# A change to a kernel

A Trainium2 kernel in Tile for eight cores. Each change is traced through the code before it is run; then its result is given, and at the end why.

## The inputs

From the reference program:

~~~python
kernel_name = 'mk_seq_postln_d1_jaxref_r2_bc0283'
_drawn_inputs = setup_float32
def setup_float32(seed: int=0):
    np.random.seed(seed)
    _w = jnp.asarray
    def _L0_attn_setup():
        import jax, jax.numpy as jnp
        import numpy as np
        import math
        HIDDEN = 512
        N_HEADS = 16
        HEAD = HIDDEN // N_HEADS
        key = jax.random.key(0)
        k1, k2, k3 = jax.random.split(key, 3)
        encodings = jax.random.normal(k1, (2, 1024, HIDDEN), dtype=jnp.float32)
        W_attn = jax.random.normal(k2, (HIDDEN, 3 * HIDDEN), dtype=jnp.float32) * 0.02
        b_attn = jnp.zeros((3 * HIDDEN,), dtype=jnp.float32)
        W_out = jax.random.normal(k3, (HIDDEN, HIDDEN), dtype=jnp.float32) * 0.02
        b_out = jnp.zeros((HIDDEN,), dtype=jnp.float32)
        return {'encodings': encodings, 'W_attn': W_attn, 'b_attn': b_attn, 'W_out': W_out, 'b_out': b_out}
    _L0_attn_in = _L0_attn_setup()
    def _L0_ffn_setup():
        import jax, jax.numpy as jnp
        import numpy as np
        CAPACITY_FACTOR = 0.5
        key = jax.random.key(0)
        ks = jax.random.split(key, 5)
        B, S, D, F = (4, 2048, 512, 2048)
        scale_in = 1.0 / np.sqrt(D)
        scale_ff = 1.0 / np.sqrt(F)
        return {'hidden_states': jax.random.normal(ks[0], (B, S, D), dtype=jnp.float32), 'w_router': jax.random.normal(ks[1], (D,), dtype=jnp.float32) * scale_in, 'W1': jax.random.normal(ks[2], (D, F), dtype=jnp.float32) * scale_in, 'b1': jnp.zeros((F,), dtype=jnp.float32), 'W2': jax.random.normal(ks[3], (F, D), dtype=jnp.float32) * scale_ff, 'b2': jnp.zeros((D,), dtype=jnp.float32)}
    _L0_ffn_in = _L0_ffn_setup()
    _d = {'L0_attn_encodings': _L0_attn_in['encodings'], 'L0_attn_W_attn': _L0_attn_in['W_attn'], 'L0_attn_b_attn': _L0_attn_in['b_attn'], 'L0_attn_W_out': _L0_attn_in['W_out'], 'L0_attn_b_out': _L0_attn_in['b_out'], 'L0_ffn_w_router': _L0_ffn_in['w_router'], 'L0_ffn_W1': _L0_ffn_in['W1'], 'L0_ffn_b1': _L0_ffn_in['b1'], 'L0_ffn_W2': _L0_ffn_in['W2'], 'L0_ffn_b2': _L0_ffn_in['b2']}
    _x0 = _d['L0_attn_encodings']
    _d['L0_attn_encodings'] = jax.random.normal(jax.random.fold_in(jax.random.key(0), 1), (8, 1024, 512), dtype=_x0.dtype)
    del _x0
    return _d
def setup_float32(seed=0):
    import zlib
    import numpy as np
    out = dict(_drawn_inputs(seed))
    spreads = {'L0_attn_b_attn': (0.0, 0.1),
     'L0_attn_b_out': (0.0, 0.1),
     'L0_ffn_b1': (0.0, 0.513),
     'L0_ffn_b2': (0.0, 0.358)}
    factors = {'L0_attn_W_attn': 2.955}
    for name, (base, spread) in spreads.items():
        noise = np.random.default_rng([zlib.crc32(name.encode()), seed]).standard_normal(out[name].shape)
        drawn = base * np.exp(spread * noise) if base else spread * noise
        out[name] = jnp.asarray(drawn.astype(out[name].dtype))
    for name, factor in factors.items():
        out[name] = (out[name] * factor).astype(out[name].dtype)
    return out
def setup_inputs():
    return {k: jnp.asarray(v).astype(jnp.bfloat16) for k, v in setup_float32(0).items()}
~~~

## The kernel

This version passes the check below.

~~~python
import math
from collections import deque
from contextlib import ExitStack
from concourse import bass, mybir
from concourse.libnrt import CoreAddress, get_dma_mask_from_physical, logical_to_physical_core_id
BF = mybir.dt.bfloat16
F32 = mybir.dt.float32
F16 = mybir.dt.float16
I32 = mybir.dt.int32
U32 = mybir.dt.uint32
AF = mybir.ActivationFunctionType
ALU = mybir.AluOpType
AX = mybir.AxisListType
ENG = mybir.EngineType
P = 128
B, S, D, F = 8, 1024, 512, 2048
H, HD = 16, 32
KD = D // P
NT = S // P
CW = 256
NCH = S // CW
FT = F // P
KSEL = S // 2
NW = KSEL // P
NE = 6
SURE = KSEL - (NT - NE) * P
EPS = 1e-5
WIN = {1: [(0, 64), (64, 192), (192, 320), (320, 448)], 2: [(448, 576), (576, 704)],
       3: [(704, 832), (832, 960), (960, 1024)]}
XR = D + 4
def input_shard_spec():
    return {"L0_attn_encodings": (("core_a", "core_b", "hbm"), None, None)}
def route(arm):
    r = arm.logical % 8
    root = logical_to_physical_core_id(arm.logical - r, arm.node_id_4)
    to = CoreAddress.from_physical(root)
    return r, dict(pid=to.pnc, routing_id=to.rid,
                   dma_engine_mask=get_dma_mask_from_physical(arm.pa.phys, root))
def arrivals(arm):
    root = logical_to_physical_core_id(arm.logical, arm.node_id_4)
    return sum(get_dma_mask_from_physical(
        logical_to_physical_core_id(arm.logical + r, arm.node_id_4), root).bit_count() for r in range(1, 8))
def kernel(tc, ins, outs):
    nc = tc.nc
    x = ins["L0_attn_encodings"]
    wa, ba = ins["L0_attn_W_attn"], ins["L0_attn_b_attn"]
    wo, bo = ins["L0_attn_W_out"], ins["L0_attn_b_out"]
    wr = ins["L0_ffn_w_router"]
    w1, b1 = ins["L0_ffn_W1"], ins["L0_ffn_b1"]
    w2, b2 = ins["L0_ffn_W2"], ins["L0_ffn_b2"]
    out = outs[0]
    groups = [list(range(8))]
    fin = {w: nc.dram_tensor(f"fin{w}", [S, D], BF) for w in WIN}
    x1d = nc.dram_tensor("x1d", [S, D], BF)
    es = ExitStack()
    cst = es.enter_context(tc.sbuf_pool(name="cst", bufs=1))
    wrk = es.enter_context(tc.sbuf_pool(name="wrk", bufs=2))
    psS = es.enter_context(tc.psum_pool(name="psS", bufs=3))
    psA = es.enter_context(tc.psum_pool(name="psA", bufs=1))
    psF = es.enter_context(tc.psum_pool(name="psF", bufs=1))
    es_att = ExitStack()
    att = es_att.enter_context(tc.sbuf_pool(name="att", bufs=1))
    es_ep = ExitStack()
    ep = es_ep.enter_context(tc.sbuf_pool(name="ep", bufs=12))
    def sc(name, shape, dt):
        return cst.tile(shape, dt, name=name)
    def sa(name, shape, dt):
        return att.tile(shape, dt, name=name)
    xn = sa("xn", [P, NT, D], BF)
    xT = sa("xT", [P, KD, S], BF)
    Wa = sa("Wa", [P, KD, 3 * D], BF)
    x1b = sc("x1b", [P, NT, D], BF)
    Wo = sc("Wo", [P, KD, D], BF)
    W1 = sc("W1", [P, KD, F], BF)
    W2 = sc("W2", [P, FT, D], BF)
    QK = sa("QK", [P, 2, KD, S], BF)
    V = sa("V", [P, NT, H, HD + 1], BF)
    xv = x[0].rearrange("(t p) d -> p t d", p=P)
    wav = wa[:, :].rearrange("(k p) n -> p k n", p=P)
    brow = sc("brow", [32, P], BF)
    warm = sc("warm", [P, 512], BF)
    nc.vector.memset(warm[:], 0.0)
    def load_wa(n0):
        nc.sync.dma_start(out=Wa[:, :, n0:n0 + CW], in_=wav[:, :, n0:n0 + CW])
    nc.sync.dma_start(out=xn[:, 0:2, :], in_=xv[:, 0:2, :])
    load_wa(0)
    load_wa(D)
    nc.scalar.dma_start(out=brow[0:12, :], in_=ba[:].rearrange("(r c) -> r c", c=P))
    nc.scalar.dma_start(out=brow[12:28, :], in_=b1[:].rearrange("(r c) -> r c", c=P))
    nc.scalar.dma_start(out=brow[28:32, :], in_=wr[:].rearrange("(r c) -> r c", c=P))
    for n0 in (CW, D + CW, 2 * D, 2 * D + CW):
        load_wa(n0)
    nc.sync.dma_start(out=xn[:, 2:4, :], in_=xv[:, 2:4, :])
    nc.sync.dma_start(out=xn[:, 4:8, :], in_=xv[:, 4:8, :])
    nc.sync.dma_start(out=Wo[:], in_=wo[:, :].rearrange("(k p) n -> p k n", p=P))
    wrb = sc("wrb", [P, D], BF)
    nc.sync.dma_start(out=wrb[:], in_=wr[:].partition_broadcast(P))
    bob = sc("bob", [P, D], BF)
    nc.sync.dma_start(out=bob[:], in_=bo[:].partition_broadcast(P))
    b2b = sc("b2b", [P, D], BF)
    nc.sync.dma_start(out=b2b[:], in_=b2[:].partition_broadcast(P))
    nc.sync.dma_start(out=W1[:], in_=w1[:, :].rearrange("(k p) n -> p k n", p=P))
    nc.sync.dma_start(out=W2[:], in_=w2[:, :].rearrange("(k p) n -> p k n", p=P))
    idb = sc("idb", [P, P], BF)
    nc.vector.memset(idb[:], 1.0)
    nc.gpsimd.affine_select(out=idb[:], in_=idb[:], pattern=[[1, P]], compare_op=ALU.is_equal,
                            fill=0.0, base=0, channel_multiplier=-1)
    idf = sc("idf", [P, P], F32)
    nc.vector.tensor_copy(idf[:], idb[:])
    tri = sc("tri", [P, P], BF)
    nc.vector.memset(tri[:], 1.0)
    nc.gpsimd.affine_select(out=tri[:], in_=tri[:], pattern=[[1, P]], compare_op=ALU.is_gt,
                            fill=0.0, base=0, channel_multiplier=-1)
    e0 = sc("e0", [P, P], BF)
    nc.vector.memset(e0[:], 0.0)
    nc.vector.memset(e0[0:1, :], 1.0)
    bhl = sc("bhl", [P, 2, D], BF)
    ones = sc("ones", [P, P], BF)
    nc.vector.memset(ones[:], 1.0)
    nc.vector.memset(V[:, :, :, HD:HD + 1], 1.0)
    iof = wrk.tile([P, KSEL], F32, name="iof", tag="xr")
    nc.gpsimd.iota(iof[:], pattern=[[1, KSEL]], base=0, channel_multiplier=0,
                   allow_small_or_imprecise_dtypes=True)
    ioh = sc("ioh", [P, KSEL], F16)
    nc.vector.tensor_scalar(ioh[:], iof[:], -1024.0, None, ALU.add)
    mhalf = sc("mhalf", [P, 2], F32)
    nc.vector.memset(mhalf[:], -0.5)
    pay = sc("pay", [P, NT, 4], BF)
    pidx = sc("pidx", [P, NT, 2], F32)
    nc.gpsimd.iota(pidx[:, :, 0], pattern=[[1, NT]], base=0, channel_multiplier=0,
                   allow_small_or_imprecise_dtypes=True)
    nc.gpsimd.iota(pidx[:, :, 1], pattern=[[0, NT]], base=0, channel_multiplier=1,
                   allow_small_or_imprecise_dtypes=True)
    nc.vector.tensor_copy(pay[:, :, 0:2], pidx[:])
    nwsum = sc("nwsum", [P, 1], F32)
    cb = sc("cb", [P, 1], F32)
    wow = sc("wow", [P, KD], F32)
    wow3 = sc("wow3", [P, KD, 3], BF)
    bias = sc("bias", [P, D], F32)
    bT = sc("bT", [P, 32], F32)
    bTb = sc("bTb", [P, 32], BF)
    R = sc("R", [P, NT, H], F32)
    s_col = sc("s_col", [P, NT], F32)
    C = sc("C", [P, NT, CW], BF)
    cnt = sc("cnt", [P, NT], F32)
    rank = sc("rank", [P, NT], F32)
    PM = sc("PM", [P, NT, KSEL], BF)
    selc = sc("selc", [P, NT], BF)
    nc.vector.memset(selc[:], 0.0)
    place = sc("place", [P, NT], F16)
    gt = sc("gt", [P, NT], F32)
    info = {}
    for w in range(NW):
        info[w] = (sc(f"gate{w}", [P, 1], F32), sc(f"idx{w}", [P, 1], I32), sc(f"xs{w}", [P, D], BF),
                   sc(f"xsT{w}", [P, KD, P], BF))
    turn = [0, True]
    def bank(shape, dt, name):
        turn[0] ^= 1
        if turn[0] and turn[1]:
            return psA.tile(shape, dt, name=name, tag="a")
        return psF.tile(shape, dt, name=name, tag="f")
    def load_xT(t):
        pt = bank([P, 2, KD, P], BF, "ptx")
        for i in range(2):
            for d in range(KD):
                nc.tensor.transpose(pt[:, i, d, :], xn[:, t + i, d * P:(d + 1) * P], idb[:])
        for i in range(2):
            nc.vector.tensor_copy(xT[:, :, (t + i) * P:(t + i + 1) * P], pt[:, i, :, :])
    def qk_mm(ps, g, c0):
        for which in range(2):
            for d in range(KD):
                nc.tensor.matmul(ps[:, which * CW:(which + 1) * CW],
                                 Wa[:, d, which * D + g * P: which * D + (g + 1) * P],
                                 xT[:, d, c0:c0 + CW], start=(d == 0), stop=(d == KD - 1))
    def qk_out(ps, g, c0):
        nc.vector.tensor_tensor(QK[:, :, g, c0:c0 + CW], ps.rearrange("p (w c) -> p w c", w=2),
                                bT[:, g:g + 5:4].unsqueeze(2).to_broadcast([P, 2, CW]), ALU.add)
    def qk(g, j):
        ps = bank([P, 512], F32, "psqm")
        qk_mm(ps[:], g, j * CW)
        qk_out(ps[:], g, j * CW)
    def v_mm(ps, t):
        for d in range(KD):
            nc.tensor.matmul(ps, xT[:, d, t * P:(t + 1) * P], Wa[:, d, 2 * D:3 * D],
                             start=(d == 0), stop=(d == KD - 1))
    def vproj(t):
        ps = bank([P, 512], F32, "psv")
        v_mm(ps[:], t)
        nc.vector.tensor_copy(V[:, t, :, 0:HD], ps[:].rearrange("p (h e) -> p h e", h=H))
    def qk2(gp, j):
        ps = psS.tile([P, 2, 512], F32, name="psq", tag="s")
        for b in range(2):
            qk_mm(ps[:, b, :], 2 * gp + b, j * CW)
        qk_out(ps[:, 0, :], 2 * gp, j * CW)
        qk_out(ps[:, 1, :], 2 * gp + 1, j * CW)
    def v2(t):
        ps = psS.tile([P, 2, 512], F32, name="psv2", tag="s")
        for b in range(2):
            v_mm(ps[:, b, :], t + b)
        for b in range(2):
            nc.vector.tensor_copy(V[:, t + b, :, 0:HD], ps[:, b, :].rearrange("p (h e) -> p h e", h=H))
    scale = 1.0 / math.sqrt(HD)
    E = {}
    def score_unit(j, g, u):
        c0 = j * CW
        diag = u == j
        st = [psS.tile([P, 2, 512], F32, name=f"ps{a}", tag="s") for a in range(2)]
        for kk in range(2):
            kt = 2 * u + kk
            q0 = P if (diag and kk) else 0
            w = CW - q0
            for h in range(4):
                hs = slice(HD * h, HD * (h + 1))
                nc.tensor.matmul(st[h // 2][:, h % 2, kk * CW: kk * CW + w],
                                 QK[hs, 1, g, kt * P:(kt + 1) * P], QK[hs, 0, g, c0 + q0:c0 + CW],
                                 start=True, stop=True)
        n = 384 if diag else 512
        for a in range(2):
            e = ep.tile([P, 2, 512], BF, name="e", tag="e")
            nc.scalar.activation(e[:, :, 0:n], st[a][:, :, 0:n], AF.Exp, scale=scale)
            if diag:
                m = e[:, :, :].rearrange("p h (b c) -> p h b c", c=CW)[:, :, :, 0:P]
                nc.gpsimd.affine_select(out=m, in_=m, pattern=[[0, 2], [0, 2], [1, P]],
                                        compare_op=ALU.is_ge, fill=0.0, base=0, channel_multiplier=-1)
            E[j, g, u, a] = e
    AV = {}
    def av_group(j, g, part=None):
        us = [j] + list(range(j))
        if part != 1:
            AV[j, g] = bank([P, 2, 4, HD + 1], F32, "av")
        av = AV[j, g]
        todo = [(u, kk, qi, h) for u in us for kk in range(2) for h in range(4) for qi in range(2)
                if not (u == j and kk == 1 and qi == 0)]
        for i, (u, kk, qi, h) in enumerate(todo):
            if part is not None and (part == 1) != (u == us[-1]):
                continue
            off = CW if (u == j and kk == 1) else kk * CW + qi * P
            nc.tensor.matmul(av[:, qi, h, :], E[j, g, u, h // 2][:, h % 2, off:off + P],
                             V[:, 2 * u + kk, 4 * g + h, :], start=(i == 0),
                             stop=(i == len(todo) - 1), skip_group_check=True)
        if part == 0:
            return
        rl = R[:, 2 * j:2 * j + 2, 4 * g:4 * g + 4]
        nc.vector.reciprocal(rl, av[:, :, :, HD])
        nc.vector.tensor_tensor(
            on[j][:, :, g * P:(g + 1) * P].rearrange("p q (h e) -> p q h e", h=4), av[:, :, :, 0:HD],
            rl.unsqueeze(3).to_broadcast([P, 2, 4, HD]), ALU.mult)
    on, OT, rs, mv, sr = {}, {}, {}, {}, {}
    def o_transpose(j, g0=0, g1=KD):
        pt = bank([P, g1 - g0, 2, P], BF, "pto")
        for g in range(g0, g1):
            for qi in range(2):
                nc.tensor.transpose(pt[:, g - g0, qi, :], on[j][:, qi, g * P:(g + 1) * P], idb[:])
        nc.vector.tensor_copy(OT[j][:, g0:g1, :].rearrange("p g c -> p (g c)"),
                              pt[:].rearrange("p g q c -> p (g q c)"))
    xrs = {}
    def resid(j):
        for t in (2 * j, 2 * j + 1):
            xrs[t] = wrk.tile([P, D], F32, name="xr", tag="xr")
            nc.gpsimd.tensor_tensor(xrs[t][:], xn[:, t, :], bias[:], ALU.add)
    def out_proj(j, qi):
        if qi == 0:
            mv[j] = wrk.tile([P, 2, 2], F32, name="mv", tag="mv")
        t = 2 * j + qi
        ps = bank([P, 512], F32, "pso")
        xr = xrs[t]
        for g in range(KD):
            nc.tensor.matmul(ps[:], OT[j][:, g, qi * P:(qi + 1) * P], Wo[:, g, :],
                             start=(g == 0), stop=(g == KD - 1))
        r = wrk.tile([P, D], F32, name="r", tag="r", bufs=4)
        rs[j, qi] = r[:]
        nc.vector.tensor_tensor(r[:], ps[:], xr[:], ALU.add)
        st = wrk.tile([P, 6], F32, name="st", tag="st")
        nc.vector.bn_stats(st[:], r[:])
        nc.vector.bn_aggr(mv[j][:, qi, :], st[:])
    def res_begin(ps, t):
        nc.tensor.matmul(ps, idb[:], xn[:, t, :], start=True, stop=False)
        for i in range(2):
            nc.tensor.matmul(ps, e0[:], bhl[:, i, :], start=False, stop=False)
    def res_end(j, qi, ps):
        for g in range(KD):
            nc.tensor.matmul(ps, OT[j][:, g, qi * P:(qi + 1) * P], Wo[:, g, :],
                             start=False, stop=(g == KD - 1))
        rs[j, qi] = ps
    def res_stats(j):
        mv[j] = wrk.tile([P, 2, 2], F32, name="mv", tag="mv")
        for qi in range(2):
            st = wrk.tile([P, 6], F32, name="st", tag="st")
            nc.vector.bn_stats(st[:], rs[j, qi])
            nc.vector.bn_aggr(mv[j][:, qi, :], st[:])
    def raw_mm(j, ps):
        for qi in range(2):
            t = 2 * j + qi
            for g in range(KD):
                nc.tensor.matmul(ps[:, qi, 0:3], OT[j][:, g, qi * P:(qi + 1) * P], wow3[:, g, :],
                                 start=(g == 0), stop=(g == KD - 1))
            for d in range(KD):
                nc.tensor.matmul(ps[:, qi, 3:4], xT[:, d, t * P:(t + 1) * P], bTb[:, 28 + d:29 + d],
                                 start=(d == 0), stop=(d == KD - 1))
    def raw_out(j, ps):
        sr[j] = wrk.tile([P, 2], F32, name="sr", tag="sr")
        nc.vector.reduce_sum(sr[j][:], ps[:], axis=AX.X)
    def raw_scores(j):
        ps = bank([P, 2, 4], F32, "pss")
        raw_mm(j, ps)
        raw_out(j, ps)
    last = {}
    def last_rows():
        for qi in range(2):
            res_begin(last["r"][:, qi, :], NT - 2 + qi)
        for qi in range(2):
            res_end(NCH - 1, qi, last["r"][:, qi, :])
        raw_mm(NCH - 1, last["s"])
    def keep(t0, t1, src):
        for t in range(t0, t1):
            for w in WIN:
                a, b = max(t * P, WIN[w][0][0]) - t * P, min(t * P + P, WIN[w][-1][1]) - t * P
                if a < b:
                    nc.sync.dma_start(out=fin[w][t * P + a:t * P + b, :], in_=src[a:b, t - t0, :])
    x1r = x1d[:, :].rearrange("(t p) d -> p t d", p=P)
    rstd_, nb_ = {}, {}
    def norm_a(j):
        mean, var = mv[j][:, :, 0], mv[j][:, :, 1]
        t1 = wrk.tile([P, 2], F32, name="t1", tag="t1")
        rstd_[j] = wrk.tile([P, 2], F32, name="rstd", tag="rstd")
        nb_[j] = wrk.tile([P, 2], F32, name="nb", tag="nb")
        nc.vector.tensor_scalar(t1[:], var, EPS, None, ALU.add)
        nc.gpsimd.tensor_tensor(rstd_[j][:], t1[:], mhalf[:], ALU.pow)
        nc.vector.scalar_tensor_tensor(nb_[j][:], mean, nwsum[:], sr[j][:], ALU.mult, ALU.add)
    def norm_s(j):
        nc.vector.scalar_tensor_tensor(s_col[:, 2 * j:2 * j + 2], nb_[j][:], cb[:], rstd_[j][:], ALU.add, ALU.mult)
    def norm_b(j, act):
        mean, var, rstd = mv[j][:, :, 0], mv[j][:, :, 1], rstd_[j]
        a = wrk.tile([P, 2], F32, name="a", tag="a")
        t2 = wrk.tile([P, 2], F32, name="t2", tag="t2")
        nm = wrk.tile([P, 2], F32, name="nm", tag="nm")
        nb1 = wrk.tile([P, 2], F32, name="nb1", tag="nb1")
        nb2 = wrk.tile([P, 2], F32, name="nb2", tag="nb2")
        base = wrk.tile([P, 2, D], BF, name="base", tag="base")
        if act:
            nc.gpsimd.tensor_scalar(nm[:], mean, -1.0, None, ALU.mult)
            nc.gpsimd.tensor_tensor(nb1[:], nm[:], rstd[:], ALU.mult)
            for qi in range(2):
                nc.scalar.activation(x1b[:, 2 * j + qi, :], rs[j, qi], AF.Identity,
                                     bias=nb1[:, qi:qi + 1], scale=rstd[:, qi:qi + 1])
        else:
            for qi in range(2):
                nc.vector.tensor_scalar(x1b[:, 2 * j + qi, :], rs[j, qi], mean[:, qi:qi + 1],
                                        rstd[:, qi:qi + 1], ALU.subtract, ALU.mult)
            nc.gpsimd.tensor_scalar(nm[:], mean, -1.0, None, ALU.mult)
        nc.sync.dma_start(out=x1r[:, 2 * j:2 * j + 2, :], in_=x1b[:, 2 * j:2 * j + 2, :])
        nc.gpsimd.tensor_tensor(t2[:], rstd[:], rstd[:], ALU.mult)
        nc.gpsimd.tensor_tensor(t2[:], t2[:], var, ALU.mult)
        nc.gpsimd.tensor_scalar(t2[:], t2[:], EPS / 4, None, ALU.add)
        nc.gpsimd.tensor_tensor(t2[:], t2[:], mhalf[:], ALU.pow)
        nc.gpsimd.tensor_tensor(a[:], t2[:], rstd[:], ALU.mult)
        nc.gpsimd.tensor_tensor(nb2[:], nm[:], a[:], ALU.mult)
        for qi in range(2):
            if act:
                nc.scalar.activation(base[:, qi, :], rs[j, qi], AF.Identity,
                                     bias=nb2[:, qi:qi + 1], scale=a[:, qi:qi + 1])
            else:
                nc.gpsimd.tensor_scalar(base[:, qi, :], rs[j, qi], a[:, qi:qi + 1], nb2[:, qi:qi + 1],
                                        ALU.mult, ALU.add)
        keep(2 * j, 2 * j + 2, base)
    def compare(j):
        pr = bank([P, 2, P], F32, "psr")
        for qi in range(2):
            nc.tensor.transpose(pr[:, qi, :], s_col[:, 2 * j + qi:2 * j + qi + 1].to_broadcast([P, P]), idf[:])
        if j < NCH - 1:
            s2 = wrk.tile([P, 2, P], F32, name="s2", tag="s2")
            nc.vector.tensor_copy(s2[:], pr[:])
            pr = s2
        prf = pr[:].rearrange("p q c -> p (q c)")
        a, b = 2 * j, 2 * j + 1
        nc.vector.tensor_scalar(C[:, a, P:], pr[:, 1, :], s_col[:, a:a + 1], None, ALU.is_le, ALU.add,
                                accum_out=cnt[:, a:a + 1])
        for i, u in enumerate((a, b)):
            dd = C[:, u, i * P:(i + 1) * P]
            nc.vector.scalar_tensor_tensor(dd, pr[:, i, :], s_col[:, u:u + 1], tri[:], ALU.is_le, ALU.mult)
            nc.vector.scalar_tensor_tensor(dd, pr[:, i, :], s_col[:, u:u + 1], dd, ALU.is_lt, ALU.max)
        for u in range(2 * j):
            nc.vector.tensor_scalar(C[:, u, :], prf, s_col[:, u:u + 1], None, ALU.is_le, ALU.add,
                                    accum_out=cnt[:, u:u + 1])
    def ranks(j):
        a, b = 2 * j, 2 * j + 1
        rp = bank([P, 2], F32, "rp")
        for i in range(2):
            us = [a + k for k in range(i + 1)] + list(range(a))
            for n, u in enumerate(us):
                nc.tensor.matmul(rp[:, i:i + 1], C[:, u, i * P:(i + 1) * P], ones[:, 0:1],
                                 start=(n == 0), stop=(n == len(us) - 1))
        if a:
            nc.vector.scalar_tensor_tensor(rank[:, 0:a], rank[:, 0:a], float(2 * P), cnt[:, 0:a],
                                           ALU.add, ALU.subtract)
        nc.vector.scalar_tensor_tensor(rank[:, a:b], rp[:, 0:1], float(P), cnt[:, a:b], ALU.add, ALU.subtract)
        nc.vector.tensor_copy(rank[:, b:b + 1], rp[:, 1:2])
    def setup_a():
        pb = bank([P, 512], F32, "psb")
        for g in range(KD):
            nc.tensor.matmul(pb[:], bTb[:, 8 + g:9 + g].to_broadcast([P, P]), Wo[:, g, :],
                             start=(g == 0), stop=(g == KD - 1))
        nc.vector.tensor_tensor(bias[:], pb[:], bob[:], ALU.add)
    def setup_b():
        nc.vector.tensor_copy(bhl[:, 0, :], bias[:])
        nc.vector.tensor_tensor(bhl[:, 1, :], bias[:], bhl[:, 0, :], ALU.subtract)
    junk = sc("junk", [P, D], BF)
    def setup_c():
        nc.vector.reduce_sum(nwsum[:], wrb[:], axis=AX.X)
        nc.vector.tensor_scalar(nwsum[:], nwsum[:], -1.0, None, ALU.mult)
        nc.vector.scalar_tensor_tensor(junk[:], bias[:], 1.0, wrb[:], ALU.mult, ALU.mult, accum_out=cb[:])
    def setup_w(g):
        nc.vector.scalar_tensor_tensor(junk[:], Wo[:, g, :], 1.0, wrb[:], ALU.mult, ALU.mult,
                                       accum_out=wow[:, g:g + 1])
    def setup_z():
        for i in range(3):
            nc.vector.tensor_copy(wow3[:, :, i], wow[:])
            if i < 2:
                nc.vector.tensor_tensor(wow[:], wow[:], wow3[:, :, i], ALU.subtract)
    def gates(t0, t1):
        nc.scalar.activation(gt[:, t0:t1], s_col[:, t0:t1], AF.Tanh, scale=0.5)
    def pays(t0, t1):
        g = gt[:, t0:t1]
        nc.vector.tensor_scalar(g, g, 0.25, 0.25, ALU.mult, ALU.add)
        nc.vector.tensor_copy(pay[:, t0:t1, 2], g)
        nc.vector.tensor_tensor(pay[:, t0:t1, 3], g, pay[:, t0:t1, 2], ALU.subtract)
    def places(sel, n):
        pp_ = bank([P, NT], F32, "pp_")
        nc.tensor.matmul(pp_[:, 0:n], tri[:], sel[:, 0:n], start=True, stop=False)
        for t in range(n - 1):
            nc.tensor.matmul(pp_[:, t + 1:n], ones[:], sel[:, t:t + 1].to_broadcast([P, n - 1 - t]),
                             start=False, stop=(t == n - 2))
        nc.vector.scalar_tensor_tensor(place[:, 0:n], sel[:, 0:n], -1024.0, pp_[:, 0:n], ALU.mult, ALU.add)
    def certain():
        nc.vector.tensor_scalar(selr[:, 0:NE], rank[:, 0:NE], float(SURE), None, ALU.is_lt)
        places(selr, NE)
        nc.vector.tensor_scalar(selc[:, 0:NE], place[:, 0:NE], P - 1024.0, None, ALU.is_lt)
    def others():
        nc.vector.scalar_tensor_tensor(selr[:], rank[:], float(KSEL), selc[:], ALU.is_lt, ALU.subtract)
        places(selr, NT)
    def onehot(w, t0, t1):
        a = max(w - 1, 0) * P
        nc.vector.tensor_tensor(PM[:, t0:t1, w * P:(w + 1) * P],
                                ioh[:, a:a + P].unsqueeze(1).to_broadcast([P, t1 - t0, P]),
                                place[:, t0:t1].unsqueeze(2).to_broadcast([P, t1 - t0, P]), ALU.is_equal)
    def fetch(w):
        n = NT if w else NE
        gate, idx, xs, xsT = info[w]
        pp = bank([P, 4], F32, "pp")
        for t in range(n):
            nc.tensor.matmul(pp[:], PM[:, t, w * P:(w + 1) * P], pay[:, t, :], start=(t == 0), stop=(t == n - 1))
        pl = wrk.tile([P, 4], F32, name="pl", tag="pl")
        nc.vector.tensor_copy(pl[:], pp[:])
        nc.vector.scalar_tensor_tensor(pl[:, 0:1], pl[:, 0:1], float(P), pl[:, 1:2], ALU.mult, ALU.add)
        nc.vector.tensor_scalar(idx[:], pl[:, 0:1], float(S - 1), None, ALU.min)
        nc.gpsimd.indirect_dma_start(
            out=xs[:], out_offset=None, in_=x1d[:, :],
            in_offset=bass.IndirectOffsetOnAxis(ap=idx[:].bitcast(U32), axis=0))
        nc.vector.tensor_tensor(gate[:], pl[:, 2:3], pl[:, 3:4], ALU.add)
    def gather_T(w, pts):
        n = NT if w else NE
        for d in range(KD):
            pt = pts[d * len(pts) // KD]
            for t in range(n):
                nc.tensor.matmul(pt[:, d % (KD // len(pts)), :], x1b[:, t, d * P:(d + 1) * P],
                                 PM[:, t, w * P:(w + 1) * P], start=(t == 0), stop=(t == n - 1))
        m = KD // len(pts)
        for k, pt in enumerate(pts):
            nc.vector.tensor_copy(info[w][3][:, k * m:(k + 1) * m, :], pt)
    def rows_T(w):
        gate, idx, xs, xsT = info[w]
        pt = bank([P, KD, P], BF, "ptg")
        for d in range(KD):
            nc.tensor.transpose(pt[:, d, :], xs[:, d * P:(d + 1) * P], idb[:])
        nc.vector.tensor_copy(xsT[:], pt[:])
    selr = sc("selr", [P, NT], BF)
    okn = sc("okn", [P, 1], BF)
    flag = sc("flag", [1, 1], I32)
    qoff = sc("qoff", [P, NT], F32)
    nc.gpsimd.iota(qoff[:], pattern=[[P, NT]], base=0, channel_multiplier=0, allow_small_or_imprecise_dtypes=True)
    def guard_a():
        cl = wrk.tile([P, NT * H], F32, name="cl", tag="cl", bufs=1)
        rf = R[:].rearrange("p t h -> p (t h)")
        nc.vector.tensor_scalar(cl[:], rf, 1e-25, 1e25, ALU.max, ALU.min)
        nc.vector.scalar_tensor_tensor(cl[:], rf, 1.0, cl[:], ALU.mult, ALU.is_equal, accum_out=okn[:])
    def guard_b():
        pf = bank([1, 1], F32, "pf")
        nc.tensor.matmul(pf[:], okn[:], ones[:, 0:1], start=True, stop=True)
        nc.vector.tensor_copy(flag[:], pf[:])
    def guard():
        v = nc.values_load(flag[:], min_val=0, max_val=P * NT * H)
        with tc.If(v < P * NT * H, preferred_fallthrough_block=False):
            with tc.sbuf_pool(name="fb", bufs=1) as fb:
                exact(fb)
    def post(j):
        return [lambda: o_transpose(j), lambda: out_proj(j, 0), lambda: out_proj(j, 1),
                lambda: (raw_scores(j), norm_a(j)), lambda: (norm_s(j), norm_b(j, False)),
                lambda: compare(j), lambda: ranks(j)]
    def early():
        return [lambda: (gates(0, NE), certain()), lambda: onehot(0, 0, NE),
                lambda: (pays(0, NE), gather_T(0, [bank([P, KD, P], F32, "ptg")[:]])), lambda: fetch(0)]
    def exact(fb):
        onf = fb.tile([P, NT, D], BF, name="onf")
        base = fb.tile([P, NT, D], BF, name="basef")
        kpos = fb.tile([P, S], F32, name="kpos")
        nc.gpsimd.iota(kpos[:], pattern=[[1, S]], base=0, channel_multiplier=-1,
                       allow_small_or_imprecise_dtypes=True)
        mk = fb.tile([P, S], F32, name="mkf")
        qm = fb.tile([P, 4, P], BF, name="qm")
        nc.vector.memset(qm[:], 0.0)
        sm = fb.tile([P, S], F32, name="sm")
        ng = fb.tile([P, S], F32, name="ng")
        em = fb.tile([P, S], BF, name="em")
        eT = fb.tile([P, NT, P], BF, name="eT")
        oT = fb.tile([P, KD, P], BF, name="oTf")
        c1 = fb.tile([P, 8], F32, name="c1")
        st = fb.tile([P, 6], F32, name="stf")
        with tc.For_i(0, NT, 1) as t:
            td = bass.ds(t, 1)
            with tc.For_i(0, KD, 1) as g:
                for h in range(4):
                    hs = slice(HD * h, HD * (h + 1))
                    nc.vector.tensor_copy(qm[hs, h, :], QK[hs, 0, bass.ds(g, 1), bass.ds(t * P, P)])
                with tc.For_i(0, 4, 1) as h:
                    ps = psS.tile([P, 2, 512], F32, name="psx", tag="s")
                    for k in range(2):
                        nc.tensor.matmul(ps[:, k, :], qm[:, bass.ds(h, 1), :],
                                         QK[:, 1, bass.ds(g, 1), k * 512:(k + 1) * 512], start=True, stop=True)
                    nc.vector.tensor_scalar(mk[:], kpos[:], qoff[:, td], None, ALU.is_le)
                    nc.vector.tensor_tensor(sm[:], ps[:].rearrange("p a c -> p (a c)"), mk[:], ALU.mult)
                    nc.vector.tensor_scalar(ng[:], mk[:], 1.0, 10000.0 / scale, ALU.subtract, ALU.mult)
                    nc.vector.tensor_tensor(sm[:], sm[:], ng[:], ALU.add)
                    nc.vector.reduce_max(c1[:, 0:1], sm[:], axis=AX.X)
                    nc.vector.tensor_scalar(c1[:, 0:1], c1[:, 0:1], -scale, None, ALU.mult)
                    nc.scalar.activation(em[:], sm[:], AF.Exp, bias=c1[:, 0:1], scale=scale)
                    pt = psF.tile([P, NT, P], BF, name="ptx2", tag="f")
                    for k in range(NT):
                        nc.tensor.transpose(pt[:, k, :], em[:, k * P:(k + 1) * P], idb[:])
                    nc.vector.tensor_copy(eT[:], pt[:])
                    av = psF.tile([P, HD + 1], F32, name="avx", tag="f")
                    for k in range(NT):
                        nc.tensor.matmul(av[:], eT[:, k, :], V[:, k, bass.ds(g * 4 + h, 1), :],
                                         start=(k == 0), stop=(k == NT - 1))
                    nc.vector.reciprocal(c1[:, 1:2], av[:, HD:HD + 1])
                    nc.vector.tensor_scalar(onf[:, td, bass.ds(g * P + h * HD, HD)], av[:, 0:HD],
                                            c1[:, 1:2], None, ALU.mult)
            pt = psF.tile([P, KD, P], BF, name="ptx3", tag="f")
            for g in range(KD):
                nc.tensor.transpose(pt[:, g, :], onf[:, td, g * P:(g + 1) * P], idb[:])
            nc.vector.tensor_copy(oT[:], pt[:])
            ps = psF.tile([P, D], F32, name="psx3", tag="f")
            for g in range(KD):
                nc.tensor.matmul(ps[:], oT[:, g, :], Wo[:, g, :], start=(g == 0), stop=(g == KD - 1))
            r = sm[:, 0:D]
            nc.vector.tensor_tensor(r, ps[:], bias[:], ALU.add)
            nc.vector.tensor_tensor(r, r, xn[:, td, :], ALU.add)
            nc.vector.bn_stats(st[:], r)
            nc.vector.bn_aggr(c1[:, 2:4], st[:])
            nc.vector.tensor_scalar(c1[:, 4:5], c1[:, 3:4], EPS, None, ALU.add)
            nc.gpsimd.tensor_tensor(c1[:, 4:5], c1[:, 4:5], mhalf[:, 0:1], ALU.pow)
            nc.vector.tensor_scalar(r, r, c1[:, 2:3], c1[:, 4:5], ALU.subtract, ALU.mult)
            nc.vector.scalar_tensor_tensor(ng[:, 0:D], r, 1.0, wrb[:], ALU.mult, ALU.mult, accum_out=s_col[:, td])
            nc.vector.tensor_copy(x1b[:, td, :], r)
            nc.vector.tensor_tensor(c1[:, 5:6], c1[:, 4:5], c1[:, 4:5], ALU.mult)
            nc.vector.tensor_scalar(c1[:, 5:6], c1[:, 5:6], c1[:, 3:4], EPS / 4, ALU.mult, ALU.add)
            nc.gpsimd.tensor_tensor(c1[:, 5:6], c1[:, 5:6], mhalf[:, 0:1], ALU.pow)
            nc.vector.tensor_scalar(base[:, td, :], r, c1[:, 5:6], None, ALU.mult)
        nc.sync.dma_start(out=x1r[:, 0:NE, :], in_=x1b[:, 0:NE, :])
        keep(0, NE, base)
        ps = psS.tile([P, NT, P], F32, name="psx4", tag="s")
        for t in range(NE):
            nc.tensor.transpose(ps[:, t, :], s_col[:, t:t + 1].to_broadcast([P, P]), idf[:])
        n = NE * P
        sr_, lt, eq = sm[:, 0:n], mk[:, 0:n], ng[:, 0:n]
        nc.vector.tensor_copy(sr_, ps[:].rearrange("p t c -> p (t c)")[:, 0:n])
        with tc.For_i(0, NE, 1) as u:
            ud = bass.ds(u, 1)
            nc.vector.tensor_scalar(lt, kpos[:, 0:n], qoff[:, ud], None, ALU.is_lt)
            nc.vector.scalar_tensor_tensor(eq, sr_, s_col[:, ud], lt, ALU.is_equal, ALU.mult, accum_out=c1[:, 6:7])
            nc.vector.tensor_scalar(eq, sr_, s_col[:, ud], None, ALU.is_gt, ALU.add, accum_out=c1[:, 7:8])
            nc.vector.tensor_tensor(rank[:, ud], c1[:, 6:7], c1[:, 7:8], ALU.add)
        for step in early():
            step()
        nc.vector.tensor_copy(on[NCH - 1][:], onf[:, NT - 2:NT, :])
        o_transpose(NCH - 1)
        last_rows()
    units = [(j, g, u) for j in range(NCH) for g in range(KD) for u in [j] + list(range(j))]
    with es, tc.manual_schedule(engines={ENG.PE, ENG.DVE, ENG.Activation}):
        wp = psF.tile([P, 512], F32, name="wp", tag="f")
        for _ in range(8):
            nc.tensor.matmul(wp[:], warm[:, 0:P], warm[:], start=True, stop=True)
        load_xT(0)
        pt = psA.tile([P, 32], BF, name="ptb", tag="a")
        nc.tensor.transpose(pt[:], brow[:], idb[0:32, 0:32])
        nc.vector.tensor_copy(bT[:], pt[:])
        nc.vector.tensor_copy(bTb[:], pt[:])
        for j in range(NCH):
            on[j] = att.tile([P, 2, D], BF, name="on", tag="on", bufs=NCH)
            OT[j] = att.tile([P, KD, CW], BF, name="OT", tag="OT", bufs=NCH)
        L = NCH - 1
        F1 = {
            4: [lambda: qk(2, 1)], 5: [lambda: qk(3, 1), setup_b], 6: [lambda: vproj(4), setup_c],
            7: [lambda: vproj(5)], 8: [lambda: qk(0, 2)],
            9: [lambda: qk(1, 2)], 10: [lambda: out_proj(0, 0)],
            11: [lambda: out_proj(0, 1), setup_z],
            12: [lambda: raw_scores(0), lambda: norm_a(0)],
            13: [lambda: qk(2, 2), lambda: norm_s(0), lambda: norm_b(0, False)], 14: [lambda: compare(0)],
            15: [lambda: out_proj(1, 0)], 16: [lambda: ranks(0)], 17: [lambda: qk(3, 2)],
            18: [lambda: raw_scores(1), lambda: norm_a(1)],
            19: [lambda: vproj(6), lambda: norm_s(1), lambda: norm_b(1, False)], 20: [lambda: vproj(7)],
            21: [lambda: compare(1)], 22: [lambda: qk(0, 3)], 23: [lambda: ranks(1)],
            24: [lambda: qk(1, 3)], 25: [lambda: out_proj(2, 0)], 26: [lambda: out_proj(2, 1)],
            27: [lambda: raw_scores(2), lambda: norm_a(2)],
            28: [lambda: qk(2, 3), lambda: norm_s(2), lambda: norm_b(2, False)], 29: [lambda: compare(2)],
            31: [lambda: ranks(2), lambda: gates(0, NE), certain], 32: [lambda: qk(3, 3)],
            33: [lambda: onehot(0, 0, NE)], 34: [lambda: pays(0, NE), lambda: gather_T(0, [bank([P, KD, P], F32, "ptg")[:]])],
            35: [lambda: fetch(0)], 36: [lambda: o_transpose(L, 1, 2)], 37: [lambda: o_transpose(L, 2, 3)],
        }
        F2 = {
            4: [setup_a], 5: [lambda: load_xT(4)], 8: [lambda: resid(0), lambda: o_transpose(0)],
            12: [lambda: resid(1), lambda: o_transpose(1)], 16: [lambda: out_proj(1, 1)], 17: [lambda: load_xT(6)],
            24: [lambda: resid(2), lambda: o_transpose(2)], 32: [lambda: o_transpose(L, 0, 1)],
        }
        qk2(0, 0)
        score_unit(*units[0])
        qk2(1, 0)
        load_xT(2)
        score_unit(*units[1])
        v2(0)
        score_unit(*units[2])
        av_group(0, 0)
        qk2(0, 1)
        setup_w(0)
        score_unit(*units[3])
        av_group(0, 1)
        setup_w(1)
        v2(2)
        setup_w(2)
        setup_w(3)
        av_group(0, 2)
        for n in range(3, len(units)):
            j, g, u = units[n]
            if n + 1 < len(units):
                score_unit(*units[n + 1])
            if n + 1 == len(units):
                last["r"] = psS.tile([P, 2, 512], F32, name="pso3", tag="s")
                av_group(j, g, 0)
                res_begin(last["r"][:, 0, :], NT - 2)
            for step in F1.get(n, []):
                step()
            if n > 3 and u == j:
                av_group(*units[n - 1][:2])
            for step in F2.get(n, []):
                step()
        av_group(L, KD - 1, 1)
        res_begin(last["r"][:, 1, :], NT - 1)
        turn[1] = False
        last["s"] = psA.tile([P, 2, 4], F32, name="pss3", tag="a")
        o_transpose(L, 3, 4)
        guard_a()
        res_end(L, 0, last["r"][:, 0, :])
        guard_b()
        res_end(L, 1, last["r"][:, 1, :])
        raw_mm(L, last["s"])
        es_ep.close()
        guard()
        nc.scalar.activation(warm[0:1, 0:1], mhalf[0:1, 0:1], AF.Gelu_apprx_tanh)
        res_stats(L)
        raw_out(L, last["s"])
        norm_a(L)
        norm_s(L)
        es_att.close()
        ffn = es.enter_context(tc.sbuf_pool(name="ffn", bufs=2))
        hT = {}
        def up(w, q):
            if q == 0:
                hT[w] = ffn.tile([P, FT, P], BF, name="hT", tag="hT")
            xsT, hp = info[w][3], psS.tile([P, 2, 512], F32, name="hp", tag="s")[:, 0, :]
            for ff in range(4):
                f = q * 4 + ff
                for d in range(KD):
                    nc.tensor.matmul(hp[:, ff * P:(ff + 1) * P], W1[:, d, f * P:(f + 1) * P], xsT[:, d, :],
                                     start=(d == 0), stop=(d == KD - 1))
            for ff in range(4):
                f = q * 4 + ff
                nc.scalar.activation(hT[w][:, f, :], hp[:, ff * P:(ff + 1) * P], AF.Gelu_apprx_tanh,
                                     bias=bT[:, 12 + f:13 + f])
        yps, yx = {}, {}
        def down(w, q0, q1):
            if q0 == 0:
                yps[w] = psA.tile([P, 512], F32, name="yp", tag="a")
            for f in range(q0 * 4, q1 * 4):
                nc.tensor.matmul(yps[w][:], hT[w][:, f, :], W2[:, f, :], start=(f == 0), stop=(f == FT - 1))
        lnv = {}
        def finish(w):
            finish_a(w)
            finish_b(w)
        def finish_a(w):
            gate, idx, xs, xsT = info[w]
            xb = ffn.tile([P, D], F32, name="xb", tag="xb")
            nc.vector.scalar_tensor_tensor(xb[:], b2b[:], gate[:], xs[:], ALU.mult, ALU.add)
            u_ = ffn.tile([P, D], F32, name="u_", tag="u_")
            nc.vector.scalar_tensor_tensor(u_[:], yps[w][:], gate[:], xb[:], ALU.mult, ALU.add)
            st = ffn.tile([P, 6], F32, name="st2", tag="st")
            mv2 = ffn.tile([P, 2], F32, name="mv2", tag="mv2")
            nc.vector.bn_stats(st[:], u_[:])
            nc.vector.bn_aggr(mv2[:], st[:])
            t1 = ffn.tile([P, 1], F32, name="t12", tag="t12")
            nc.vector.tensor_scalar(t1[:], mv2[:, 1:2], EPS / 4, None, ALU.add)
            nc.gpsimd.tensor_tensor(t1[:], t1[:], mhalf[:, 0:1], ALU.pow)
            lnv[w] = u_, mv2, t1
        def finish_b(w):
            gate, idx, xs, xsT = info[w]
            u_, mv2, t1 = lnv[w]
            yb = ffn.tile([P, XR], BF, name="yb", tag="yb")
            yx[w] = yb
            nc.vector.tensor_scalar(yb[:, 0:D], u_[:], mv2[:, 0:1], t1[:], ALU.subtract, ALU.mult)
            if w > 1:
                nc.vector.tensor_copy(yb[:, D:D + 2].bitcast(I32), idx[:])
                nc.vector.tensor_scalar(yb[:, D + 2:D + 4], idx[:].to_broadcast([P, 2]),
                                        float(WIN[w][0][0]), None, ALU.is_lt)
            for v in range(max(w, 1), NW):
                nc.gpsimd.indirect_dma_start(
                    out=fin[v][:, :], out_offset=bass.IndirectOffsetOnAxis(ap=idx[:].bitcast(U32), axis=0),
                    in_=yb[:, 0:D], in_offset=None)
                if w and v == w:
                    send(w)
        def send(w):
            for arm in tc.SwitchCoreId([ENG.Pool, ENG.SP], n=128):
                r, to = route(arm)
                if r:
                    for k, (a, b) in enumerate(WIN[w]):
                        cc.remote_dma(land[w][k][:, r - 1], fin[w][a:b, :],
                                      remote_sem=sem[w, k], **to)
                    if w > 1:
                        cc.remote_dma(landT[w][:, r], yx[w][:], remote_sem=sem[w, "t"], **to)
                    continue
                a, b = WIN[w][0][0], WIN[w][-1][1]
                nc.sync.dma_start(out=out[0, a:b, :], in_=fin[w][a:b, :])
                if w == 1:
                    cc.wait_entry_barrier(synchronizes=[land[1][0][:]])
                for k, (a, b) in enumerate(WIN[w]):
                    cc.wait_inc(sem[w, k], arrivals(arm), acquire=[land[w][k][:]])
                    nc.sync.dma_start(out=out[1:, a:b, :].rearrange("b p d -> p b d"), in_=land[w][k][:])
                if w > 1:
                    cc.wait_inc(sem[w, "t"], arrivals(arm), acquire=[landT[w][:]])
        def late_rows():
            mk = ffn.tile([P, NW, B], F32, name="mk", bufs=1)
            m1 = ffn.tile([P, 1], BF, name="m1", bufs=1)
            nc.vector.memset(mk[:], 0.0)
            for i in landT:
                nc.vector.tensor_copy(mk[:, i, 1:], landT[i][:, 1:, D + 2])
                nc.vector.tensor_copy(mk[:, i, 0:1], yx[i][:, D + 2:D + 3])
            with nc.allow_low_precision("a count of at most 24"):
                nc.vector.reduce_sum(m1[:], mk[:].rearrange("p i b -> p (i b)"), axis=AX.X)
            pf = psF.tile([1, 1], F32, name="pl8", tag="f")
            nc.tensor.matmul(pf[:], m1[:], ones[:, 0:1], start=True, stop=True)
            nc.vector.tensor_copy(late[:], pf[:])
            v = nc.values_load(late[:], min_val=0, max_val=P * B * NW)
            with tc.If(v > 0, preferred_fallthrough_block=False):
                for i in landT:
                    for r in range(B):
                        row = landT[i][:, r, :] if r else yx[i][:]
                        ix = ffn.tile([P, 1], I32, name="ix", tag="ix")
                        nc.vector.tensor_scalar(ix[:], row[:, D:D + 2].bitcast(I32), r * S, None, ALU.add)
                        nc.gpsimd.indirect_dma_start(
                            out=out[:, :, :].rearrange("b s d -> (b s) d"),
                            out_offset=bass.IndirectOffsetOnAxis(ap=ix[:].bitcast(U32), axis=0),
                            in_=row[:, 0:D], in_offset=None)
        land = {w: [ffn.tile([b - a, B - 1, D], BF, name=f"land{w}{k}", bufs=1)
                    for k, (a, b) in enumerate(WIN[w])] for w in WIN}
        landT = {w: ffn.tile([P, B, XR], BF, name=f"landT{w}", bufs=1) for w in range(2, NW)}
        late = ffn.tile([1, 1], I32, name="late", bufs=1)
        for i in landT:
            nc.vector.memset(landT[i][:, :, D:XR], 0.0)
        shared = [t[:] for w in land for t in land[w]] + [t[:] for t in landT.values()]
        keys = [(w, k) for w in WIN for k in range(len(WIN[w]))] + [(w, "t") for w in landT]
        with tc.collective(replica_groups=groups, shared_outs=shared, sems=len(keys)) as cc:
            sem = dict(zip(keys, cc.sems))
            up(0, 0)
            up(0, 1)
            compare(L)
            up(0, 2)
            norm_b(L, True)
            up(0, 3)
            gates(NE, NT)
            down(0, 0, 2)
            ranks(L)
            down(0, 2, 3)
            others()
            down(0, 3, 4)
            onehot(1, 0, 4)
            onehot(1, 4, NT)
            onehot(2, 0, NT)
            gather_T(1, [psF.tile([P, 2, P], F32, name="ptg", tag="f")[:],
                         psS.tile([P, 2, 512], F32, name="ptg1", tag="s")[:, 0, 0:2 * P].rearrange("p (d c) -> p d c", c=P)])
            pays(NE, NT)
            up(1, 0)
            fetch(1)
            fetch(2)
            up(1, 1)
            up(1, 2)
            finish_a(0)
            onehot(3, 0, NT)
            up(1, 3)
            finish_b(0)
            down(1, 0, 2)
            fetch(3)
            down(1, 2, 3)
            rows_T(2)
            down(1, 3, 4)
            up(2, 0)
            finish(1)
            for q in range(1, 4):
                up(2, q)
            rows_T(3)
            down(2, 0, 4)
            up(3, 0)
            finish(2)
            for q in range(1, 4):
                up(3, q)
            down(3, 0, 4)
            finish(3)
        late_rows()
~~~

## The check

Each version is built for the chip and then run in the instruction-level simulator with its race detector on. The run must end, and the outputs must be finite and agree with the reference within bounds. A version can fail by a data race, a semaphore race, a deadlock, NaN or inf, wrong values, a read of memory that it has not written, or a refusal by the build. The simulator fills memory that was never written with NaN and refuses most reads of bytes that still belong to an earlier tile. Tile gives a tile its slot at its first write; tiles of one tag take their slots in the order in which the code first writes them, while other ready work may be reordered; a deadlock over slots is found when the kernel is built. The race detector takes semaphore waits and drains, with what follows from them, as order. Queue order serves between TensorE's matmuls and transposes, except in the row-tile case below; on another engine it does not order a compute instruction's write after an earlier compute instruction's read, whatever the distance. It also counts as data races, when nothing orders them, two engines on one PSUM bank and 32-partition quadrant, reads included; two matmuls from different row tiles of one tiling mode into one bank and quadrant; and two Pool instructions in which different Q7 cores both read or both write the same 16 partitions, the cores being counted from each operand's start partition. A wait on an engine's compute instruction covers its earlier compute instructions. Most reads of SBUF or PSUM bytes last written under another tensor's name are refused, padding included.

## Change 1, to the kernel above

~~~diff
--- before.py
+++ after.py
@@ -25,8 +25,8 @@
 NE = 6
 SURE = KSEL - (NT - NE) * P
 EPS = 1e-5
-WIN = {1: [(0, 64), (64, 192), (192, 320), (320, 448)], 2: [(448, 576), (576, 704)],
-       3: [(704, 832), (832, 960), (960, 1024)]}
+WIN = {1: [(0, 128), (128, 256), (256, 384), (384, 500)], 2: [(500, 628), (628, 750)],
+       3: [(750, 878), (878, 960), (960, 1024)]}
 XR = D + 4
 def input_shard_spec():
     return {"L0_attn_encodings": (("core_a", "core_b", "hbm"), None, None)}
@@ -735,6 +735,8 @@
                     if w > 1:
                         cc.remote_dma(landT[w][:, r], yx[w][:], remote_sem=sem[w, "t"], **to)
                     continue
+                if w > 1:
+                    nc.gpsimd.tensor_copy(landT[w][:, 0, D:XR], yx[w][:, D:XR])
                 a, b = WIN[w][0][0], WIN[w][-1][1]
                 nc.sync.dma_start(out=out[0, a:b, :], in_=fin[w][a:b, :])
                 if w == 1:
@@ -749,8 +751,7 @@
             m1 = ffn.tile([P, 1], BF, name="m1", bufs=1)
             nc.vector.memset(mk[:], 0.0)
             for i in landT:
-                nc.vector.tensor_copy(mk[:, i, 1:], landT[i][:, 1:, D + 2])
-                nc.vector.tensor_copy(mk[:, i, 0:1], yx[i][:, D + 2:D + 3])
+                nc.vector.tensor_copy(mk[:, i, :], landT[i][:, :, D + 2])
             with nc.allow_low_precision("a count of at most 24"):
                 nc.vector.reduce_sum(m1[:], mk[:].rearrange("p i b -> p (i b)"), axis=AX.X)
             pf = psF.tile([1, 1], F32, name="pl8", tag="f")
~~~

### Trace

1. The diff, in order.
 - `WIN`: bounds become 500 and 750. Chunk heights become 128, 128, 128, 116; 128, 122; 128, 82, 64. This touches the `land` tiles, `keep`, the `remote_dma` slices, the `out` slices and the late flag's threshold. The count of chunks, and so of keys and semaphores, stays at 4+2+3, plus two "t" keys.
 - `send`, root arm: a Pool copy of `yx[w][:, D:XR]` into `landT[w][:, 0, D:XR]` for w 2 and 3.
 - `late_rows`: one copy of all eight slots into `mk[:, i, :]`; the read of `yx` for the flag goes.

2. Coverage. Window 1 is 0..500, window 2 is 500..750, window 3 is 750..1024, with no gap. In `keep`, t=0 gives w=1 a=0, b=128. At t=3, w=1 gives rows 0..116 and w=2 gives 116..128. At t=5, w=2 gives 0..110 and w=3 110..128. At t=7, w=3 gives 0..128. Every `fin[w]` row that is sent is written.

3. Space. A `land` tile takes 7*512*2 = 7168 bytes per partition whatever its height. There are nine as before, so the total is unchanged. No height exceeds 128.

4. Do wider windows send rows too early? `finish_b(w)` scatters to `fin[v]` for `v in range(max(w, 1), NW)`, so a row selected late for an earlier window misses it. Such a row has `idx < WIN[w][0][0]` and sets the flag in D+2. About 64 other selected rows lie before 384, so 128 others reach about row 512. A boundary at 500 leaves a margin of some six rows, and 750 about nine. Over eight batches the late path is likely to be taken on the root.

5. Does the late path give right values? On the root, row r≥1 comes from `landT[i][:, r, :]`, written whole by the remote sends and acquired by `cc.wait_inc(sem[w, "t"], ...)`. Row 0 comes from `yx[i][:]`. The int32 view starts at byte 1032r+1024, a multiple of 4. `ix` is at most 8191, exact in fp32. Non-late rows are rewritten with the same values. The scatter writes `out` after the window stores, a write after write on a tensor that Tile tracks.

6. Could another core enter the branch? Its `landT` columns 0:D are unwritten. With the new `mk[:, i, :]` its slot 0 holds the memset zero, as the copy stands after `continue`, and no core sends to it. So v=0 there and the branch is skipped. The removed line would have raised v from its own late rows, so the new form guards this.

7. The Pool copy. `yx[w]` D..D+2 is written by `tensor_copy` and D+2..D+4 by `tensor_scalar`, both for w>1, before `send`. Both operands are SBUF bf16, which suits Pool. Index halves pass as tiny bf16 numbers; slot 0's index columns are never read. The flags are 0 or 1, exact.

8. Does the copy race with a remote write? Slot 0 takes bytes 1024..1031; slot 1 starts at 1032, and remote writes hit r≥1. The DVE memset of `landT` precedes it as a tracked write. The DVE read in `late_rows` follows both copy and acquire through Tile's dependencies. Pool is in the arm's engine list. `yb` has two slots: w=2 and w=3 hold them last, so `yx` survives.

9. The `mk` copy is [P, 8] from a strided [P, 8]. All D+2 columns were set by the memset, then by remote or Pool writes. The count per partition is at most 16, exact in bf16.

10. Semaphore counts with heights 116, 122 and 82. `arrivals` sums mask bits and ignores shape. The Trainium skill's DMA page says a copy uses the largest engine count that divides the slowest dims, and on HWDGE the sequencer posts the missing increments; only the full count means landed. The wait is on the full total. How `remote_dma` splits 122 rows over a mask is not printed. The skill does not say so for remote copies, so this stays a residual risk and not a finding.

11. Weighing. No fault follows from the printed lines. The riskiest new access is the copy into the shared `landT[w][:, 0, D:XR]`, closed by disjoint slots and by the `acquire` before the DVE read. The odd chunk heights and the now likely late branch are what remains. The forecast is a pass.

Verdict before the run: it passes the check (chance of passing: 70 in 100).

### Result

The version passed the check.

## Why change 1 passed

A near version read memory that it had not written, or went out of bounds:

~~~text
concourse.bass_interp.WorkerFailure: Worker process crashed during simulation: 5 (exit code 1)
Worker 5 raised RuntimeError: Attempt to read data for sbuf tensor landT2_2431 (id: 238) accessed memory that's potentially conflicting with
- OT_244 (line 599, id: 73)
- OT_246 (line 599, id: 75)
~~~

From that version to this one:

~~~diff
--- before.py
+++ after.py
@@ -736,4 +736,6 @@
                         cc.remote_dma(landT[w][:, r], yx[w][:], remote_sem=sem[w, "t"], **to)
                     continue
+                if w > 1:
+                    nc.gpsimd.tensor_copy(landT[w][:, 0, D:XR], yx[w][:, D:XR])
                 a, b = WIN[w][0][0], WIN[w][-1][1]
                 nc.sync.dma_start(out=out[0, a:b, :], in_=fin[w][a:b, :])
@@ -750,6 +752,5 @@
             nc.vector.memset(mk[:], 0.0)
             for i in landT:
-                nc.vector.tensor_copy(mk[:, i, 1:], landT[i][:, 1:, D + 2])
-                nc.vector.tensor_copy(mk[:, i, 0:1], yx[i][:, D + 2:D + 3])
+                nc.vector.tensor_copy(mk[:, i, :], landT[i][:, :, D + 2])
             with nc.allow_low_precision("a count of at most 24"):
                 nc.vector.reduce_sum(m1[:], mk[:].rearrange("p i b -> p (i b)"), axis=AX.X)
~~~

The weak place is the branch `tc.If(v > 0, ...)` in `late_rows`, which every core reaches. It reads `row[:, 0:D]` of `landT[i][:, r, :]`. Columns 0:D are filled only by `cc.remote_dma(landT[w][:, r], ...)`, whose target is the root; elsewhere only D:XR is written, by `nc.vector.memset(landT[i][:, :, D:XR], 0.0)`. A core other than the root must therefore find v = 0.

The near version took slot 0 of `mk` from the core's own `yx[i]`. With `WIN` at 500 and 750, a core that selects a row before its window's start sets its own flag. Worker 5 then entered the branch and read `landT2`, whose bytes still belonged to `OT`; the message names the tensors and not the instruction, but the read must be the scatter of a slot r≥1, since every other read of `landT` takes only columns that the memset wrote.

Here `mk[:, i, :]` reads slot 0 of `landT`. That stays the memset's zero except in the root's arm, where `nc.gpsimd.tensor_copy(landT[w][:, 0, D:XR], yx[w][:, D:XR])` stands after `continue`. So only the root can enter, and its slots 1 to 7 are held by `acquire=[landT[w][:]]`.

The first kernel has the near version's lines; its earlier boundaries, 448 and 704, evidently kept every other core's own flag at zero. The deciding rule, no read of another tile's bytes, comes from the task's check and the message.

The trace in hindsight. Step 6 decided it: slot 0 "holds the memset zero" off the root, and the removed line "would have raised v from its own late rows", which is what the near run shows.

Step 4 rested on an estimate of the selection density; the near run confirms a late row on worker 5. Its flag also travels to the root, so there the late branch was very likely taken in the passing run, and its values agreed with the reference, as step 5 argued. Step 10 rested on the unprinted splitting of `remote_dma`; the pass settles heights 116, 122 and 82 for the simulator alone. On a chip: not run.

To carry over. When a change makes a rare runtime branch likely on a multi-core kernel, check on each core which data sets its condition and whether that core has written everything the branch reads.
